# Masked cross-attention, layer norms and a top-2 mixture-of-experts feed-forward

A Trainium2 kernel in raw Bass, and a series of changes to it. Each change is traced through the code, then its result is given.

The first phase runs masked cross-attention per batch in slots of one 128-row tile: the PE transposes and multiplies, the scalar, vector and gpsimd engines split operands into high and low parts for three matmul passes, and `root_out` supplies `rstd` and `shift2` for the layer norms. The normalised rows go to `xn_dram`, and residual plus bias goes to `out`. The vector engine then builds routing tables in `work` and `resid` and a plan of 128-row expert tiles. In the second phase the gpsimd engine gathers each tile's rows, the PE runs the two expert layers in four chunks, `y_out` scales the result into `probs[:, 0, :]`, and an accumulating scatter adds it to `out`, while the sync engine loads the next expert's weights. All order between engines comes from counted semaphores, several of which are given a starting value by `sem_inc`.

## The inputs

The reference program's inputs, by name, type and shape:

~~~text
x: float32 [4, 512, 512]
ctx_2048: float32 [4, 512, 512]
mask_BxS2_bk0: bool [4, 512]
L0_ffn_router_weight: float32 [8, 512]
L0_ffn_w_in: float32 [8, 2048, 512]
L0_ffn_w_out: float32 [8, 512, 1024]
L0_ffn_bias: float32 [512]
~~~

## The kernel

This version passes the check below. Parts that the changes do not touch are left out, as marked.

~~~python
from contextlib import ExitStack
import concourse.bass as bass
from concourse import mybir
P = 128
F32 = mybir.dt.float32
F32R = mybir.dt.float32r
F16 = mybir.dt.float16
I32 = mybir.dt.int32
ALU = mybir.AluOpType
ACT = mybir.ActivationFunctionType
AX = mybir.AxisListType.X
TOP_K = 2
HI, LO = 0, 1
PASSES = ((HI, HI), (HI, LO), (LO, HI))
CHUNKS = 4
LN_EPS = 1e-5
NEG = -1e30
LOWEST = -3.0e38
def xattn_moe_kernel(nc, x, ctx_rows, ctx_cols, mask, router_cols, w_in, w_out, bias, out):
    T, D = x.shape
    B, M, _ = ctx_rows.shape
    E = router_cols.shape[1]
    KD = D // P
    KM = M // P
    TT = T // P
    TB = TT // B
    WI = w_in.shape[3]
    WO = w_out.shape[3]
    CF = WI // KD
    CG = CF // 2
    KS = CG // P
    SLOT_TILES = (TOP_K * T - E) // P + E
    ST1 = SLOT_TILES + 1
    SCALE = float(D) ** -0.5
    assert T % P == 0 and D == 512 and M == 512 and KS == 2 and TB == 4 and WO == KS * D
    xn_dram = nc.dram_tensor("xn_rows", (T, D), F32, kind="Internal").ap()
    with ExitStack() as ctx:
        def sb(name, shape, dt=F32):
            return ctx.enter_context(nc.sbuf_tensor(name, shape, dt))
        def sem(name):
            return ctx.enter_context(nc.semaphore(name))
        def sems(name, n):
            return [sem(f"{name}{i}") for i in range(n)]
        resid = sb("resid", [P, TT, D])
        win = sb("win", [P, 2, CHUNKS, WI], F32R)
# ... lines 46 to 49 left out
        rowsT = [sb(f"rowsT{i}", [P, 2, KD, P], F32R) for i in range(2)]
        work = sb("work", [P, 2, D])
        probs = sb("probs", [P, 2, D])
        gT = [sb(f"gT{i}", [P, 2, KS, P], F32R) for i in range(2)]
# ... lines 54 to 85 left out
        CTXW = 2 * 2 * KD * M
        def ctx_part(par, kind, part, k):
            off = kind * 2 * KD * M + part * KD * M + k * M
            return win_flat[:, bass.ds(par * CTXW + off, M)]
        probsT = [wout_flat[:, i * 2 * M:(i + 1) * 2 * M].rearrange("p (h k q) -> p h k q", h=2, k=KM)
                  for i in range(2)]
        MASK_AT = 4 * M
        mask_neg = wout_flat[:, MASK_AT:MASK_AT + 2 * M]
        ones_r = wout_flat[:, MASK_AT + 2 * M:MASK_AT + 2 * M + P]
        silus = [work[:, 0, i * CG:(i + 1) * CG] for i in range(2)]
        gated = [work[:, 1, i * CG:(i + 1) * CG] for i in range(2)]
        hot = resid[:].rearrange("p t d -> p (t d)")
        CT = TOP_K * TT
        lane_hot = hot[:, 0:CT * P].rearrange("p (q l) -> p q l", l=P)
        tile_hot = hot[:, CT * P:CT * (P + 3 * ST1)].rearrange("p (q i l) -> p q i l", i=3, l=ST1)
        tables = work[:].rearrange("p h d -> p (h d)").rearrange("p (i e t) -> p i e t", e=E, t=TT)
        (logits_et, both_et, before_et, upto_et, top1_et, top2_et, eq_et, _) = (tables[:, i, :, :] for i in range(8))
        small = rows[:, 1, 0:P]
        small_plan = rows[:, 1, P:P + E * ST1]
        plan_f = probs[0:1, 1, 0:7 * ST1].rearrange("p (i t) -> p i t", i=7)
        ctx_raw = [raw_in[:, 2, :].rearrange("p (k m) -> p k m", k=KD),
                   raw_in[:, 3, :].rearrange("p (k m) -> p k m", k=KD)]
        rows2 = raw_out[:, 0, :].rearrange("p (j d) -> p j d", j=2)
        rows2T = raw_out[:, 1, :].rearrange("p (j k q) -> p j k q", j=2, k=KD)
        mask_i = raw_out[:, 2, 0:M].bitcast(I32)
        bias_bc = raw_out[:, 3, M:2 * M]
        bank = [ctx.enter_context(nc.psum_tensor(f"bank{i}", [P, 512], F32)) for i in range(8)]
        b_rowsT = bank[0:2]
        b_scores = bank[2:4]
        b_probsT, b_rows2T, b_read, b_logits = bank[4:8]
        b_h = bank[0:4]
        b_gT = bank[4:6]
        b_xT, b_y = bank[6:8]
        x_in, x_rest, ctxT_in, ctxR_in, mask_in, router_in, bias_in, spare_zero = (sem(n) for n in (
            "x_in", "x_rest", "ctxT_in", "ctxR_in", "mask_in", "router_in", "bias_in", "spare_zero"))
        consts = sem("consts")
        stats, rs_in, rs_sqrt, rs_step, rstd_ready = (sem(n) for n in ("stats", "rs_in", "rs_sqrt", "rs_step", "rstd_ready"))
        rows_ready, rowsT_done, rowsT_hi, rowsT_lo = (sem(n) for n in ("rows_ready", "rowsT_done", "rowsT_hi", "rowsT_lo"))
        ctx_hi, ctx_ready = sems("ctx_hi", 2), sems("ctx_ready", 2)
        mask_done = sem("mask_done")
        scores_done, maxed, negmax, exp_done = (sem(n) for n in ("scores_done", "maxed", "negmax", "exp_done"))
        probsT_done, probsT_hi, probsT_lo, read_done = (sem(n) for n in ("probsT_done", "probsT_hi", "probsT_lo", "read_done"))
        norm_step, resid_done, mv2_done = sem("norm_step"), sem("resid_done"), sem("mv2_done")
        xn_stored = sems("xn_stored", 2)
        rows2_ready, rows2T_done, rows2T_copied, logits_done, biased, out_based = (
            sem(n) for n in ("rows2_ready", "rows2T_done", "rows2T_copied", "logits_done", "biased", "out_based"))
        route, gate_exp, chosen, counts_done, onehots, token_sum, tokens_ready, plan_ready = (
            sem(n) for n in ("route", "gate_exp", "chosen", "counts_done", "onehots", "token_sum", "tokens_ready", "plan_ready"))
        raw_sem = sems("raw", CHUNKS)
        win_hi, win_ready, wout_hi, wout_ready = (sems(n, CHUNKS) for n in ("win_hi", "win_ready", "wout_hi", "wout_ready"))
        idx_ready, gathered, xT_done, xT_hi, xT_ready = (sem(n) for n in ("idx_ready", "gathered", "xT_done", "xT_hi", "xT_ready"))
        h_ready, silu_done, g_done, gT_done, gT_hi, gT_ready = (
            sem(n) for n in ("h_ready", "silu_done", "g_done", "gT_done", "gT_hi", "gT_ready"))
        y_part, y_copied, idx_to_ready, y_added = sem("y_part"), sem("y_copied"), sem("idx_to_ready"), sem("y_added")
        order = sem("order")
        x_tiles = x.rearrange("(n p) d -> p n d", p=P)
        out_tiles = out[0:T, :].rearrange("(n p) d -> p n d", p=P)
        xn_tiles = xn_dram.rearrange("(n p) d -> p n d", p=P)
        def at(tensor, i):
            return tensor[:, bass.ds(i, 1), :].rearrange("p o d -> p (o d)")
        def col(tensor, i):
            return tensor[:, bass.ds(i, 1)]
        block = ctx.enter_context(nc.Block())
        def ctx_pieces(b, j, last=False):
            pieces = []
            if not last:
                pieces.append((0, b + 1, j))
            if j < TB // 2:
                pieces.append((1, b, j + KM // 2))
            elif not last:
                pieces.append((1, b + 1, j - TB // 2))
            return pieces
        @block.sync
        def _(sp):
            def load_ctx(kind, b):
                src = (ctx_cols, ctx_rows)[kind]
                sp.dma_start(ctx_raw[kind], src[bass.ds(b, 1), :, :].rearrange("o (k p) m -> p (o k) m", p=P)).then_inc(
                    (ctxT_in, ctxR_in)[kind], 16)
            def load_mask(b):
                sp.dma_start(mask_i, mask[bass.ds(b, 1), :].to_broadcast((P, M))).then_inc(mask_in, 16)
            def load_win(c, e, **kw):
                sp.dma_start(raw_in[:, c, :], w_in[bass.ds(e, 1), c, :, :].rearrange("o p w -> (o p) w"), **kw).then_inc(raw_sem[c], 16)
            def load_wout(c, e, **kw):
                sp.dma_start(raw_out[:, c, :], w_out[bass.ds(e, 1), c, :, :].rearrange("o p w -> (o p) w"), **kw).then_inc(raw_sem[c], 16)
            def store_batch(b):
                for j in range(TB):
                    n = TB * b + j
                    sp.wait_ge(rows2_ready, n + 1)
                    sp.sem_inc(order, 1)
                    sp.dma_start(at(xn_tiles, n), rows2[:, j % 2, :]).then_inc(xn_stored[j % 2], 16)
                sp.wait_ge(biased, TB * b + TB)
                sp.sem_inc(order, 1)
                sp.dma_start(out_tiles[:, bass.ds(TB * b, TB), :], resid[:, bass.ds(TB * b, TB), :]).then_inc(out_based, 16)
            for p in range(2):
                sp.sem_inc(xn_stored[p], 16)
            sp.dma_start(resid[:, 0:TB, :], x_tiles[:, 0:TB, :]).then_inc(x_in, 16)
            load_ctx(0, 0)
            load_mask(0)
            load_ctx(1, 0)
            sp.dma_start(resid[:, TB:TT, :], x_tiles[:, TB:TT, :]).then_inc(x_rest, 16)
            sp.dma_start(router[:], router_cols.rearrange("(k p) e -> p k e", p=P)).then_inc(router_in, 16)
            sp.dma_start(bias_bc, bias.to_broadcast((P, D))).then_inc(bias_in, 16)
            sp.wait_ge(consts, 2)
            sp.dma_start(out[T:T + P, :], work[:, 0, :]).then_inc(spare_zero, 16)
            for c in (0, 1):
                load_win(c, 0)
            def batch(b, first=False, last=False):
                if not last:
                    sp.wait_ge(ctx_ready[0], KD * b + KD)
                    sp.sem_inc(order, 1)
                    load_ctx(0, b + 1)
                    sp.wait_ge(mask_done, 2 * b + 2)
                    sp.sem_inc(order, 1)
                    load_mask(b + 1)
                    sp.wait_ge(ctx_ready[1], KM * b + KM)
                    sp.sem_inc(order, 1)
                    load_ctx(1, b + 1)
                if not first:
                    store_batch(b - 1)
            batch(0, first=True)
            with sp.Fori(1, B - 1) as b:
# ... lines 207 to 219 left out
                sp.wait_ge(raw_sem[c], 16)
                load_wout(c, 0)
            sp.wait_ge(plan_ready, 1)
            first = sp.snap(sp.value_load(plan[0:1, 0, 0:1], min_val=0, max_val=E - 1))
            for c in range(CHUNKS):
                sp.wait_ge(win_ready[c], 1)
                sp.wait_ge(wout_ready[c], 1)
                sp.sem_inc(order, 1)
                load_win(c, first, cond=(first != 0))
                load_wout(c, first, cond=(first != 0))
            with sp.Fori(0, SLOT_TILES) as t:
                live = sp.snap(sp.value_load(plan[0:1, 3, bass.ds(t, 1)], min_val=0, max_val=1))
                with sp.If(live != 0):
                    wanted = sp.snap(sp.value_load(plan[0:1, 2, bass.ds(t, 1)], min_val=0, max_val=1))
                    e = sp.snap(sp.value_load(nxt[0:1, bass.ds(t, 1)], min_val=0, max_val=E - 1))
                    split = sp.snap(t + 2)
                    for c in range(CHUNKS):
                        sp.wait_ge(wout_ready[c], split)
                        sp.sem_inc(order, 1)
                        sp.wait_ge(h_ready, 4 * t + c + 1)
                        sp.sem_inc(order, 1)
                        load_win(c, e, cond=(wanted != 0))
                        load_wout(c, e, cond=(wanted != 0))
            used = sp.snap(sp.value_load(in_use[0:1, 0:1], min_val=1, max_val=SLOT_TILES))
            loads = sp.snap(32 * used + 64)
            sp.wait_ge(y_added, 16 * used)
            sp.sem_inc(order, 1)
            for c in range(CHUNKS):
                sp.wait_ge(raw_sem[c], loads)
                sp.sem_inc(order, 1)
        @block.gpsimd
        def _(pool):
            pool.memset(ones[:], 1.0).then_inc(consts, 1)
            pool.memset(work[:, 0, :], 0.0).then_inc(consts, 1)
            pool.memset(mask_neg.bitcast(F32), 0.0).then_inc(consts, 1)
            pool.memset(ones_r.bitcast(F32), 1.0).then_inc(consts, 1)
            pool.memset(not_first[:], 1.0).then_inc(consts, 1)
            pool.wait_ge(consts, 5)
            pool.affine_select(ident[:], ones[:], pattern=[[-1, P]], compare_op=ALU.is_equal, fill=0.0,
                               base=0, channel_multiplier=1).then_inc(consts, 1)
            pool.affine_select(earlier[:], ones[:], pattern=[[1, P]], compare_op=ALU.is_gt, fill=0.0,
                               base=0, channel_multiplier=-1).then_inc(consts, 1)
            pool.memset(not_first[:, :, 0:1], 0.0).then_inc(consts, 1)
            for dst, pattern, base, per_partition in (
                    (lane_ids, [[1, P]], 0, 0), (falling, [[-1, E]], E, 0), (tile_starts, [[P, TT]], 0, 0),
                    (token_ids, [[P, TT]], 1, 1), (spare_row, [[0, 1]], T + 1, 1)):
                pool.iota(dst[:], pattern=pattern, base=base, channel_multiplier=per_partition,
                          allow_small_or_imprecise_dtypes=True).then_inc(consts, 1)
            def ctx_lo(kind, b, k):
                pool.wait_ge(ctx_hi[kind], KD * b + k + 1)
                pool.sem_inc(order, 1)
                pool.tensor_tensor(ctx_part(b % 2, kind, LO, k), ctx_raw[kind][:, k, :],
                                   ctx_part(b % 2, kind, HI, k), ALU.subtract).then_inc(ctx_ready[kind], 1)
            def add_bias(b, j):
                n = TB * b + j
                pool.wait_ge(rows2_ready, n + 1)
                pool.sem_inc(order, 1)
                pool.tensor_tensor(at(resid, n), at(resid, n), bias_bc, ALU.add).then_inc(biased, 1)
            def batch(b, first=False, last=False):
                for j in range(TB):
                    for piece in ctx_pieces(b, j, last):
                        ctx_lo(*piece)
                if not first:
                    for j in range(TB):
                        add_bias(b - 1, j)
            for k in range(KD):
                ctx_lo(0, 0, k)
            for k in range(KM // 2):
                ctx_lo(1, 0, k)
            pool.wait_ge(bias_in, 16)
            batch(0, first=True)
            with pool.Fori(1, B - 1) as b:
# ... lines 292 to 295 left out
            def lo_of(kind, c):
                dst, raw = ((win, raw_in), (wout, raw_out))[kind]
                return pool.tensor_tensor(dst[:, LO, c, :], raw[:, c, :], dst[:, HI, c, :], ALU.subtract)
            def wout_lo(c, r, flag):
                with pool.If(flag != 0):
                    pool.wait_ge(wout_hi[c], r + 1)
                    lo_of(1, c).then_inc(wout_ready[c], 1)
                with pool.Else():
                    pool.wait_ge(wout_hi[c], r + 1)
                    pool.wait_ge(wout_ready[c], r)
                    pool.sem_inc(order, 1)
                    pool.tensor_copy(sink_pool[:, c:c + 1], ones[:, 0:1]).then_inc(wout_ready[c], 1)
            def gather(t):
                pool.wait_ge(idx_ready, t + 1)
                pool.sem_inc(order, 1)
                pool.indirect_dma_start(rows[:, 0, :], None, xn_dram,
                                        bass.IndirectOffsetOnAxis(idx[:], 0)).then_inc(gathered, 16)
            for c in range(CHUNKS):
                pool.wait_ge(win_hi[c], 1)
                lo_of(0, c).then_inc(win_ready[c], 1)
            for c in range(CHUNKS):
                pool.wait_ge(wout_hi[c], 1)
                lo_of(1, c).then_inc(wout_ready[c], 1)
            for p in range(2):
                pool.wait_ge(xn_stored[p], 16 * (TT // 2) + 16)
            pool.wait_ge(out_based, 16 * B)
            pool.wait_ge(spare_zero, 16)
            pool.wait_ge(tokens_ready, 1)
            pool.tensor_copy(idx[:], token_of[:, 0:1]).then_inc(idx_ready, 1)
            gather(0)
            pool.wait_ge(plan_ready, 1)
            changed = pool.snap(pool.value_load(plan[0:1, 1, 0:1], min_val=0, max_val=1))
            for c in range(CHUNKS - 1):
                wout_lo(c, 1, changed)
            def tile(t):
                this_changed = pool.snap(pool.value_load(plan[0:1, 1, bass.ds(t, 1)], min_val=0, max_val=1))
                next_changed = pool.snap(pool.value_load(plan[0:1, 1, bass.ds(t + 1, 1)], min_val=0, max_val=1))
                pool.wait_ge(gathered, 16 * t + 16)
                pool.tensor_copy(idx[:], col(token_of, t + 1)).then_inc(idx_ready, 1)
                pool.wait_ge(xT_done, t + 1)
                gather(t + 1)
                wout_lo(CHUNKS - 1, t + 1, this_changed)
                for c in range(CHUNKS - 1):
                    wout_lo(c, t + 2, next_changed)
                pool.wait_ge(y_added, 16 * t)
                pool.tensor_copy(idx_to[:], col(target_of, t)).then_inc(idx_to_ready, 1)
                pool.wait_ge(idx_to_ready, t + 1)
                pool.wait_ge(y_copied, t + 2)
                pool.sem_inc(order, 1)
                pool.indirect_dma_start(out, bass.IndirectOffsetOnAxis(idx_to[:], 0), probs[:, 0, :], None,
                                        compute_op=ALU.add).then_inc(y_added, 16)
            with pool.Fori(0, SLOT_TILES) as t:
                live = pool.snap(pool.value_load(plan[0:1, 3, bass.ds(t, 1)], min_val=0, max_val=1))
                with pool.If(live != 0):
                    tile(t)
            used = pool.snap(pool.value_load(in_use[0:1, 0:1], min_val=1, max_val=SLOT_TILES))
            pool.wait_ge(gathered, 16 * used + 16)
        @block.tensor
        def _(pe):
            pe.sem_inc(rowsT_done, 2)
            pe.sem_inc(scores_done, 2)
            pe.sem_inc(probsT_done, 2)
# ... lines 358 to 361 left out
            pe.sem_inc(y_part, 2)
            pe.wait_ge(consts, 7)
            def transposes(dst, src, n):
                for k in range(n):
                    mm = pe.transpose(dst[:, k * P:(k + 1) * P], src[:, k * P:(k + 1) * P], ident[:])
                return mm
            def rows_turn(n, j):
                pe.wait_ge(rows_ready, n + 1)
                pe.wait_ge(rowsT_lo, n + 1)
                transposes(b_rowsT[j % 2], rows[:, j % 2, :], KD).then_inc(rowsT_done, 1)
# ... lines 372 to 385 left out
            def probs_turn(n, j):
                pe.wait_ge(exp_done, n + 3)
                pe.wait_ge(probsT_lo, n + 1)
                transposes(b_probsT, probs[:, j % 2, :], KM).then_inc(probsT_done, 1)
            def read(n, b, j):
                par = b % 2
                pe.wait_ge(ctx_ready[1], KM * b + KM)
                pe.wait_ge(probsT_lo, n + 2)
                pe.wait_ge(resid_done, n + 2)
                m = 0
                for k in range(KM):
                    for s, v in PASSES:
                        mm = pe.matmul(b_read[:], probsT[j % 2][:, s, k, :], ctx_part(par, 1, v, k),
                                       start=(m == 0), stop=(m == 3 * KM - 1))
                        m += 1
                mm.then_inc(read_done, 1)
            def rows2_turn(b, j):
                n = TB * b + j
                pe.wait_ge(rows2_ready, n + 1)
                pe.wait_ge(rows2T_copied, n + 1)
                transposes(b_rows2T, rows2[:, j % 2, :], KD).then_inc(rows2T_done, 1)
            def logits(b, j):
                n = TB * b + j
                pe.wait_ge(rows2T_copied, n + 2)
                for k in range(KD):
                    mm = pe.matmul(b_logits[:, bass.ds(n * E, E)], rows2T[:, j % 2, k, :], router[:, k, :],
                                   start=(k == 0), stop=(k == KD - 1))
                mm.then_inc(logits_done, 1)
            def slot(b, j, first=False, last=False):
# ... lines 415 to 430 left out
                if not first and j == 3:
                    logits(b - 1, 2)
                    rows2_turn(b - 1, 3)
                    logits(b - 1, 3)
            pe.wait_ge(router_in, 16)
            rows_turn(0, 0)
            for j in range(TB):
# ... lines 438 to 458 left out
            def x_turn(t):
                pe.wait_ge(gathered, 16 * t + 16)
                pe.wait_ge(xT_ready, t + 1)
                transposes(b_xT, rows[:, 0, :], KD).then_inc(xT_done, 1)
            def up(t, c):
                if c == 0:
                    pe.wait_ge(xT_ready, t + 2)
                pe.wait_ge(win_ready[c], t + 2)
                pe.wait_ge(g_done, 4 * t + c + 1)
                m = 0
                for k in range(KD):
                    for s, v in PASSES:
                        mm = pe.matmul(b_h[c][:], rowsT[0][:, s, k, :], win[:, v, c, k * CF:(k + 1) * CF],
                                       start=(m == 0), stop=(m == 3 * KD - 1))
                        m += 1
                mm.then_inc(h_ready, 1)
            def g_turn(t, c):
                pe.wait_ge(g_done, 4 * t + c + 5)
                pe.wait_ge(gT_ready, 4 * t + c + 1)
                transposes(b_gT[c % 2], gated[c % 2], KS).then_inc(gT_done, 1)
            def down(t, c):
                pe.wait_ge(gT_ready, 4 * t + c + 3)
                pe.wait_ge(wout_ready[c], t + 2)
                if c == 0:
                    pe.wait_ge(y_copied, t + 1)
                m = 0
                for k in range(KS):
                    for s, v in PASSES:
                        mm = pe.matmul(b_y[:], gT[c % 2][:, s, k, :], wout[:, v, c, k * D:(k + 1) * D],
                                       start=(c == 0 and m == 0), stop=(c == CHUNKS - 1 and m == 3 * KS - 1))
                        m += 1
                mm.then_inc(y_part, 1)
            def tile(t):
                up(t, 1)
                g_turn(t, 0)
                up(t, 2)
                g_turn(t, 1)
                down(t, 0)
                up(t, 3)
                g_turn(t, 2)
                down(t, 1)
                x_turn(t + 1)
                down(t, 2)
                g_turn(t, 3)
                up(t + 1, 0)
                down(t, 3)
# ... lines 505 to 507 left out
            with pe.Fori(0, SLOT_TILES) as t:
                live = pe.snap(pe.value_load(plan[0:1, 3, bass.ds(t, 1)], min_val=0, max_val=1))
                with pe.If(live != 0):
                    tile(t)
        @block.scalar
        def _(act):
            act.sem_inc(exp_done, 2)
            act.sem_inc(rows2T_copied, 1)
            def root(r, cols):
                act.wait_ge(rs_in, r + 1)
                act.activation(ve[:, 1, cols], ve[:, 0, cols], ACT.Sqrt).then_inc(rs_sqrt, 1)
            def ctx_hi_of(kind, b, k):
                act.wait_ge((ctxT_in, ctxR_in)[kind], 16 * b + 16)
                act.activation(ctx_part(b % 2, kind, HI, k), ctx_raw[kind][:, k, :], ACT.Copy).then_inc(ctx_hi[kind], 1)
            def split_ctx(b, j, first, last):
                for kind, of, k in ctx_pieces(b, j, last):
                    if kind == 0:
                        act.wait_ge(scores_done, TB * b + 2)
                    elif j >= 2:
                        act.wait_ge(read_done, TB * b + 2)
                    elif not first:
                        act.wait_ge(read_done, TB * b - TB + 2)
                    ctx_hi_of(kind, of, k)
            def rows_hi(n, j):
                act.wait_ge(rowsT_done, n + 3)
                act.wait_ge(scores_done, n + 1)
                act.activation(rowsT[j % 2][:, HI, :, :].rearrange("p k q -> p (k q)"), b_rowsT[j % 2][:], ACT.Copy).then_inc(rowsT_hi, 1)
            def exps(n, j):
                act.wait_ge(negmax, n + 1)
                act.wait_ge(probsT_done, n + 1)
                act.activation(probs[:, j % 2, :], b_scores[j % 2][:], ACT.Exp, bias=smax[:, j, 1:2], scale=SCALE,
                               accum_out=smax[:, j, 2:3]).then_inc(exp_done, 1)
            def probs_hi(n, j):
                act.wait_ge(probsT_done, n + 3)
                act.wait_ge(read_done, n + 1)
                act.activation(probsT[j % 2][:, HI, :, :].rearrange("p k q -> p (k q)"), b_probsT[:], ACT.Copy).then_inc(probsT_hi, 1)
            def normalise2(b, j):
                n = TB * b + j
                act.wait_ge(rstd_ready, 2 * b + 6)
                act.wait_ge(rows2T_done, n + 1)
                act.wait_ge(xn_stored[j % 2], 32 * b + 16 * (j // 2) + 16)
                act.activation(rows2[:, j % 2, :], at(resid, n), ACT.Identity, bias=shift2[:, j:j + 1],
                               scale=rstd[:, j:j + 1]).then_inc(rows2_ready, 1)
            def rows2_copy(b, j):
                n = TB * b + j
                act.wait_ge(rows2T_done, n + 3)
                act.wait_ge(logits_done, n + 1)
                act.activation(rows2T[:, j % 2, :, :].rearrange("p k q -> p (k q)"), b_rows2T[:], ACT.Copy).then_inc(rows2T_copied, 1)
            def slot(b, j, first=False, last=False):
                n = TB * b + j
                if not (last and j == TB - 1):
                    rows_hi(n + 1, j + 1)
                if j == 2:
                    root(b + 1, slice(TB, 2 * TB) if first else slice(0, TB) if last else slice(0, 2 * TB))
                if not first and j == 2:
                    normalise2(b - 1, 0)
# ... lines 564 to 600 left out
            def hi_of(kind, c):
                dst, raw = ((win, raw_in), (wout, raw_out))[kind]
                return act.activation(dst[:, HI, c, :], raw[:, c, :], ACT.Copy)
            def split(kind, c, r, flag, used=None):
                done = (win_hi, wout_hi)[kind][c]
                with act.If(flag != 0):
                    if used is not None:
                        act.wait_ge(*used)
                    act.wait_ge(raw_sem[c], 32 * r + 32)
                    hi_of(kind, c).then_inc(done, 1)
                with act.Else():
                    act.wait_ge(done, r)
                    act.copy(sink_act[:, kind * CHUNKS + c:kind * CHUNKS + c + 1], ones[:, 0:1]).then_inc(done, 1)
            def win_split(c, t, flag):
                split(0, c, t + 1, flag, (h_ready, 4 * t + c - 3))
            def wout_split(c, t, flag):
                split(1, c, t + 1, flag, (y_part, 4 * t + c - 1))
            def x_hi(t):
                act.wait_ge(xT_done, t + 1)
                act.activation(rowsT[0][:, HI, :, :].rearrange("p k q -> p (k q)"), b_xT[:], ACT.Copy).then_inc(xT_hi, 1)
            def silu(t, c):
                act.wait_ge(h_ready, 4 * t + c + 1)
                act.wait_ge(g_done, 4 * t + c + 3)
                act.activation(silus[c % 2], b_h[c][:, 0:CG], ACT.Silu).then_inc(silu_done, 1)
            def g_hi(t, c):
                act.wait_ge(gT_done, 4 * t + c + 3)
                act.wait_ge(y_part, 4 * t + c + 1)
                act.activation(gT[c % 2][:, HI, :, :].rearrange("p k q -> p (k q)"), b_gT[c % 2][:, 0:CG], ACT.Copy).then_inc(gT_hi, 1)
            def tile(t):
                silu(t, 1)
                g_hi(t, 0)
                next_changed = act.snap(act.value_load(plan[0:1, 1, bass.ds(t + 1, 1)], min_val=0, max_val=1))
                win_split(0, t + 1, next_changed)
                silu(t, 2)
                g_hi(t, 1)
                win_split(1, t + 1, next_changed)
                this_changed = act.snap(act.value_load(plan[0:1, 1, bass.ds(t, 1)], min_val=0, max_val=1))
                wout_split(CHUNKS - 1, t, this_changed)
                silu(t, 3)
                g_hi(t, 2)
                win_split(2, t + 1, next_changed)
                act.wait_ge(h_ready, 4 * t + 4)
                x_hi(t + 1)
                wout_split(0, t + 1, next_changed)
                g_hi(t, 3)
                silu(t + 1, 0)
                win_split(3, t + 1, next_changed)
                wout_split(1, t + 1, next_changed)
                wout_split(2, t + 1, next_changed)
# ... lines 650 to 655 left out
            act.wait_ge(plan_ready, 1)
            changed = act.snap(act.value_load(plan[0:1, 1, 0:1], min_val=0, max_val=1))
            split(0, 0, 1, changed)
            x_hi(0)
            for c in (1, 2, 3):
                split(0, c, 1, changed)
            silu(0, 0)
            for c in range(CHUNKS - 1):
                split(1, c, 1, changed)
            with act.Fori(0, SLOT_TILES) as t:
                live = act.snap(act.value_load(plan[0:1, 3, bass.ds(t, 1)], min_val=0, max_val=1))
                with act.If(live != 0):
                    tile(t)
        @block.vector
        def _(dve):
            dve.sem_inc(rowsT_lo, 2)
            dve.sem_inc(probsT_lo, 1)
            dve.sem_inc(resid_done, 2)
            dve.sem_inc(g_done, 4)
            dve.sem_inc(gT_ready, 2)
            dve.sem_inc(xT_ready, 1)
            dve.sem_inc(y_copied, 1)
            FIRST, SECOND, BOTH = slice(TB, 2 * TB), slice(0, TB), slice(0, 2 * TB)
            def stats1(b, js):
                for j in js:
                    n = TB * b + j
                    dve.bn_stats(bn1[:, j, :], at(resid, n)).then_inc(stats, 1)
                dve.wait_ge(stats, 2 * TB * b + 2 * js[0] + 2)
                if not (isinstance(b, int) and b == 0):
                    dve.wait_ge(rows_ready, TB * b - TB + js[-1] + 1)
                dve.sem_inc(order, 1)
                for j in js:
                    dve.bn_aggr(mvs[:, TB + j, :], bn1[:, j, :]).then_inc(stats, 1)
            def root_in(r, cols):
                dve.tensor_scalar(ve[:, 0, cols], mvs[:, cols, 1], LN_EPS, None, ALU.add).then_inc(rs_in, 1)
            def root_out(r, cols, second):
                n = cols
                dve.wait_ge(rs_sqrt, r + 1)
                dve.reciprocal(ve[:, 2, n], ve[:, 1, n]).then_inc(rs_step, 1)
                dve.wait_ge(rs_step, 4 * r + 1)
# ... lines 696 to 700 left out
                dve.wait_ge(rs_step, 4 * r + 4)
                dve.tensor_tensor(rstd[:, n], ve[:, 2, n], ve[:, 3, n], ALU.mult).then_inc(rstd_ready, 1)
                dve.wait_ge(rstd_ready, 2 * r + 1)
                if second:
                    dve.scalar_tensor_tensor(out=shift2[:], in0=mvs[:, 0:TB, 0], scalar=-1.0, in1=rstd[:, 0:TB],
                                             op0=ALU.mult, op1=ALU.mult).then_inc(rstd_ready, 1)
                    dve.wait_ge(rstd_ready, 2 * r + 2)
                else:
                    dve.sem_inc(rstd_ready, 1)
            def normalise(n, j):
                dve.wait_ge(rowsT_done, n + 1)
                dve.tensor_scalar(rows[:, j % 2, :], at(resid, n), mvs[:, TB + j, 0:1],
                                  rstd[:, TB + j:TB + j + 1], ALU.subtract, ALU.mult).then_inc(rows_ready, 1)
            def rows_lo(n, j):
                dve.wait_ge(rowsT_hi, n + 1)
                hl = rowsT[j % 2]
                dve.tensor_tensor(hl[:, LO, :, :].rearrange("p k q -> p (k q)"), b_rowsT[j % 2][:],
                                  hl[:, HI, :, :].rearrange("p k q -> p (k q)"), ALU.subtract).then_inc(rowsT_lo, 1)
            def mask_row(b):
                dve.wait_ge(mask_in, 16 * b + 16)
                dve.tensor_scalar(mask_neg[0:1, bass.ds((b % 2) * M, M)], mask_i[0:1, :], -1.0, -NEG / SCALE,
                                  ALU.add, ALU.mult).then_inc(mask_done, 1)
                dve.tensor_reduce(valid[:, bass.ds(b, 1)], mask_i, AX, ALU.max).then_inc(mask_done, 1)
            def row_max(n, j):
                dve.wait_ge(scores_done, n + 3)
                dve.tensor_reduce(smax[:, j, 0:1], b_scores[j % 2][:], AX, ALU.max).then_inc(maxed, 1)
                dve.wait_ge(maxed, n + 1)
                dve.tensor_scalar(smax[:, j, 1:2], smax[:, j, 0:1], -SCALE, None, ALU.mult).then_inc(negmax, 1)
            def probs_lo(n, j):
                dve.wait_ge(probsT_hi, n + 1)
                dve.tensor_tensor(probsT[j % 2][:, LO, :, :].rearrange("p k q -> p (k q)"), b_probsT[:],
                                  probsT[j % 2][:, HI, :, :].rearrange("p k q -> p (k q)"), ALU.subtract).then_inc(probsT_lo, 1)
            def residual(n, b, j):
# ... lines 734 to 741 left out
                dve.wait_ge(resid_done, n + 3)
                dve.sem_inc(order, 1)
                dve.bn_stats(bn2[:, j, :], at(resid, n)).then_inc(norm_step, 1)
                dve.wait_ge(norm_step, 3 * n + 3)
                dve.sem_inc(order, 1)
                dve.bn_aggr(mvs[:, j, :], bn2[:, j, :]).then_inc(mv2_done, 1)
            def slot(b, j, first=False, last=False):
# ... lines 749 to 760 left out
                if not last and j < 2:
                    if j == 0:
                        dve.wait_ge(x_rest, 16)
                        dve.sem_inc(order, 1)
                    stats1(b + 1, (2 * j, 2 * j + 1))
                if j == 1:
# ... lines 767 to 771 left out
                if j == 3 and not last:
                    mask_row(b + 1)
            dve.wait_ge(consts, 3)
            dve.wait_ge(x_in, 16)
            stats1(0, (0, 1))
            stats1(0, (2, 3))
# ... lines 778 to 797 left out
            steps = [0]
            def step(ins):
                ins.then_inc(route, 1)
                steps[0] += 1
                dve.wait_ge(route, steps[0])
            def by_expert(table):
                return table.rearrange("p e t -> p t e")
            def per_tile(a):
                return a.unsqueeze(1).to_broadcast((P, E, TT))
            def per_expert(a):
                return a.unsqueeze(2).to_broadcast((P, E, TT))
            def flat(a):
                return a.rearrange("p e t -> p (e t)")
            max1, max2, first1, first2, gate_sum = (small[:, i * TT:(i + 1) * TT] for i in range(5))
            n_tiles, ends, starts = (small[:, 5 * TT + i * E:5 * TT + (i + 1) * E] for i in range(3))
            dve.wait_ge(logits_done, TT + 2)
            dve.wait_ge(consts, 13)
            dve.wait_ge(spare_zero, 16)
            step(dve.tensor_copy(by_expert(logits_et), b_logits[:, 0:TT * E].rearrange("p (t e) -> p t e", e=E)))
            def pick(top, first, most):
                step(dve.tensor_reduce(most, by_expert(logits_et), AX, ALU.max))
                step(dve.tensor_tensor(eq_et, logits_et, per_tile(most), ALU.is_equal))
                step(dve.tensor_tensor(eq_et, eq_et, per_expert(falling[:]), ALU.mult))
                step(dve.tensor_reduce(first, by_expert(eq_et), AX, ALU.max))
                step(dve.tensor_tensor(top, per_expert(falling[:]), per_tile(first), ALU.is_equal))
            pick(top1_et, first1, max1)
            step(dve.tensor_scalar(eq_et, top1_et, 2.0, -1.0, ALU.mult, ALU.add))
            step(dve.scalar_tensor_tensor(out=logits_et, in0=eq_et, scalar=LOWEST, in1=logits_et, op0=ALU.mult, op1=ALU.min))
            pick(top2_et, first2, max2)
            step(dve.tensor_tensor(both_et, top1_et, top2_et, ALU.add))
            step(dve.tensor_tensor_scan(flat(upto_et), flat(not_first[:]), flat(both_et), 0.0, ALU.mult, ALU.add))
            dve.tensor_tensor(before_et, upto_et, both_et, ALU.subtract).then_inc(chosen, 1)
            dve.tensor_tensor(gate_in[:], max2, max1, ALU.subtract).then_inc(gate_exp, 1)
            dve.wait_ge(gate_exp, 2)
            step(dve.tensor_scalar(gate_sum, gate_out[:], 1.0, None, ALU.add))
# ... lines 833 to 851 left out
            def per_choice(a, n):
                return a.rearrange("p c t -> p (c t)").unsqueeze(2).to_broadcast((P, CT, n))
# ... lines 854 to 887 left out
            def win_lo(c, r, flag):
                with dve.If(flag != 0):
                    dve.wait_ge(win_hi[c], r + 1)
                    dve.tensor_tensor(win[:, LO, c, :], raw_in[:, c, :], win[:, HI, c, :], ALU.subtract).then_inc(win_ready[c], 1)
                with dve.Else():
                    dve.wait_ge(win_hi[c], r + 1)
                    dve.wait_ge(win_ready[c], r)
                    dve.tensor_copy(sink_dve[:, c:c + 1], ones[:, 0:1]).then_inc(win_ready[c], 1)
            def x_lo(t):
                dve.wait_ge(xT_hi, t + 1)
                dve.tensor_tensor(rowsT[0][:, LO, :, :].rearrange("p k q -> p (k q)"), b_xT[:],
                                  rowsT[0][:, HI, :, :].rearrange("p k q -> p (k q)"), ALU.subtract).then_inc(xT_ready, 1)
            def product(t, c):
                dve.wait_ge(silu_done, 4 * t + c + 1)
                dve.wait_ge(gT_done, 4 * t + c + 1)
                dve.tensor_tensor(gated[c % 2], b_h[c][:, CG:CF], silus[c % 2], ALU.mult).then_inc(g_done, 1)
            def g_lo(t, c):
                dve.wait_ge(gT_hi, 4 * t + c + 1)
                dve.tensor_tensor(gT[c % 2][:, LO, :, :].rearrange("p k q -> p (k q)"), b_gT[c % 2][:, 0:CG],
                                  gT[c % 2][:, HI, :, :].rearrange("p k q -> p (k q)"), ALU.subtract).then_inc(gT_ready, 1)
            def y_out(t):
                dve.wait_ge(y_part, 4 * t + CHUNKS + 2)
                dve.wait_ge(y_added, 16 * t)
                dve.sem_inc(order, 1)
                dve.tensor_scalar(probs[:, 0, :], b_y[:], col(gate_of, t), None, ALU.mult).then_inc(y_copied, 1)
            def tile(t):
                next_changed = dve.snap(dve.value_load(plan[0:1, 1, bass.ds(t + 1, 1)], min_val=0, max_val=1))
                for c in (1, 2, 3):
                    product(t, c)
                    g_lo(t, c - 1)
                    win_lo(c - 1, t + 2, next_changed)
                x_lo(t + 1)
                g_lo(t, 3)
                product(t + 1, 0)
                y_out(t)
                win_lo(3, t + 2, next_changed)
            dve.wait_ge(plan_ready, 1)
            changed = dve.snap(dve.value_load(plan[0:1, 1, 0:1], min_val=0, max_val=1))
            win_lo(0, 1, changed)
            x_lo(0)
# ... lines 928 to 930 left out
            with dve.Fori(0, SLOT_TILES) as t:
                live = dve.snap(dve.value_load(plan[0:1, 3, bass.ds(t, 1)], min_val=0, max_val=1))
                with dve.If(live != 0):
                    tile(t)
def kernel(x, ctx_2048, mask_BxS2_bk0, L0_ffn_router_weight, L0_ffn_w_in, L0_ffn_w_out, L0_ffn_bias):
# ... lines 936 to 938 left out
    B, S, D = x.shape
    E, H = L0_ffn_w_out.shape[0], L0_ffn_w_out.shape[2]
    CG = H // CHUNKS
# ... lines 942 to 955 left out
    aps = [nc.dram_tensor(name, a.shape, mybir.dt.from_np(a.dtype), kind="ExternalInput").ap()
           for name, a in arrays.items()]
    out = nc.dram_tensor("out", (B * S + P, D), F32, kind="ExternalOutput").ap()
# ... lines 959 to 962 left out
~~~

## The check

Each version is built for the chip and then run in the instruction-level simulator with its race detector on. The run must end, and the outputs must be finite and agree with the reference within bounds. A version can fail by a data race (a PSUM bank conflict among them), a semaphore race, a deadlock, NaN or inf, wrong values, a read of memory that it has not written, or a refusal by the build. The simulator fills memory that was never written with NaN and refuses most reads of bytes that still belong to an earlier tile.

## Change 1, to the kernel above

~~~diff
--- before.py
+++ after.py
@@ -116,8 +116,8 @@
         b_h = bank[0:4]
         b_gT = bank[4:6]
         b_xT, b_y = bank[6:8]
-        x_in, x_rest, ctxT_in, ctxR_in, mask_in, router_in, bias_in, spare_zero = (sem(n) for n in (
-            "x_in", "x_rest", "ctxT_in", "ctxR_in", "mask_in", "router_in", "bias_in", "spare_zero"))
+        x_in, x_rest, ctxT_in, ctxR_in, mask_in, router_in, bias_in = (sem(n) for n in (
+            "x_in", "x_rest", "ctxT_in", "ctxR_in", "mask_in", "router_in", "bias_in"))
         consts = sem("consts")
         stats, rs_in, rs_sqrt, rs_step, rstd_ready = (sem(n) for n in ("stats", "rs_in", "rs_sqrt", "rs_step", "rstd_ready"))
         rows_ready, rowsT_done, rowsT_hi, rowsT_lo = (sem(n) for n in ("rows_ready", "rowsT_done", "rowsT_hi", "rowsT_lo"))
@@ -185,8 +185,6 @@
             sp.dma_start(resid[:, TB:TT, :], x_tiles[:, TB:TT, :]).then_inc(x_rest, 16)
             sp.dma_start(router[:], router_cols.rearrange("(k p) e -> p k e", p=P)).then_inc(router_in, 16)
             sp.dma_start(bias_bc, bias.to_broadcast((P, D))).then_inc(bias_in, 16)
-            sp.wait_ge(consts, 2)
-            sp.dma_start(out[T:T + P, :], work[:, 0, :]).then_inc(spare_zero, 16)
             for c in (0, 1):
                 load_win(c, 0)
             def batch(b, first=False, last=False):
@@ -242,7 +240,7 @@
                         load_wout(c, e, cond=(wanted != 0))
             used = sp.snap(sp.value_load(in_use[0:1, 0:1], min_val=1, max_val=SLOT_TILES))
             loads = sp.snap(32 * used + 64)
-            sp.wait_ge(y_added, 16 * used)
+            sp.wait_ge(y_added, 16 * used + 16)
             sp.sem_inc(order, 1)
             for c in range(CHUNKS):
                 sp.wait_ge(raw_sem[c], loads)
@@ -255,6 +253,7 @@
             pool.memset(ones_r.bitcast(F32), 1.0).then_inc(consts, 1)
             pool.memset(not_first[:], 1.0).then_inc(consts, 1)
             pool.wait_ge(consts, 5)
+            pool.dma_start(out[T:T + P, :], work[:, 0, :]).then_inc(y_added, 16)
             pool.affine_select(ident[:], ones[:], pattern=[[-1, P]], compare_op=ALU.is_equal, fill=0.0,
                                base=0, channel_multiplier=1).then_inc(consts, 1)
             pool.affine_select(earlier[:], ones[:], pattern=[[1, P]], compare_op=ALU.is_gt, fill=0.0,
@@ -319,7 +318,7 @@
             for p in range(2):
                 pool.wait_ge(xn_stored[p], 16 * (TT // 2) + 16)
             pool.wait_ge(out_based, 16 * B)
-            pool.wait_ge(spare_zero, 16)
+            pool.wait_ge(y_added, 16)
             pool.wait_ge(tokens_ready, 1)
             pool.tensor_copy(idx[:], token_of[:, 0:1]).then_inc(idx_ready, 1)
             gather(0)
@@ -337,7 +336,7 @@
                 wout_lo(CHUNKS - 1, t + 1, this_changed)
                 for c in range(CHUNKS - 1):
                     wout_lo(c, t + 2, next_changed)
-                pool.wait_ge(y_added, 16 * t)
+                pool.wait_ge(y_added, 16 * t + 16)
                 pool.tensor_copy(idx_to[:], col(target_of, t)).then_inc(idx_to_ready, 1)
                 pool.wait_ge(idx_to_ready, t + 1)
                 pool.wait_ge(y_copied, t + 2)
@@ -812,7 +811,7 @@
             n_tiles, ends, starts = (small[:, 5 * TT + i * E:5 * TT + (i + 1) * E] for i in range(3))
             dve.wait_ge(logits_done, TT + 2)
             dve.wait_ge(consts, 13)
-            dve.wait_ge(spare_zero, 16)
+            dve.wait_ge(y_added, 16)
             step(dve.tensor_copy(by_expert(logits_et), b_logits[:, 0:TT * E].rearrange("p (t e) -> p t e", e=E)))
             def pick(top, first, most):
                 step(dve.tensor_reduce(most, by_expert(logits_et), AX, ALU.max))
~~~

The change issues the zero store to the spare rows of out from the gpsimd queue, counts it on y_added instead of spare_zero, and raises some y_added waits by 16. Two things are to be checked: whether the zero store has finished reading work[:, 0, :] before the routing tables overwrite it, and whether y_out overwrites probs[:, 0, :] only after the previous tile's scatter has completed.

Five `pool.memset` lines add 1 each to consts, the second one clearing `work[:, 0, :]`, and `pool.wait_ge(consts, 5)` stands ahead of the new `dma_start`. The gpsimd engine then holds at `pool.wait_ge(y_added, 16)` before its tile loop, so no scatter can add to y_added until the store's 16 have landed. `dve.wait_ge(y_added, 16)` therefore means the whole zero store, and it precedes the first write to `logits_et`.

In y_out, 16 * t is now met by the zero store and t - 1 scatters, so scatter t - 1 needs another order. The gpsimd queue issues it before gather(t + 1). `x_turn(t + 1)` waits for gathered at 16t + 32, all t + 2 gathers, ahead of `down(t, 2)`; y_out(t) needs y_part at 4t + 6, every down of tile t.

The Trainium skill, "DMA: Bandwidth & Descriptors", states that only one SWDGE queue is allocated, that all 16 engines post a SWDGE increment, and that on one queue of an engine a completed later descriptor means earlier ones have finished reading. Scatter t - 1 has read `probs[:, 0, :]` before y_out(t) writes it.

Verdict: it passes the check.

Result: the version passed the check.

## Change 2, on top of change 1

~~~diff
--- before.py
+++ after.py
@@ -232,9 +232,10 @@
                     e = sp.snap(sp.value_load(nxt[0:1, bass.ds(t, 1)], min_val=0, max_val=E - 1))
                     split = sp.snap(t + 2)
                     for c in range(CHUNKS):
+                        h = sp.snap(4 * t + c + 1)
                         sp.wait_ge(wout_ready[c], split)
-                        sp.sem_inc(order, 1)
-                        sp.wait_ge(h_ready, 4 * t + c + 1)
+                        sp.wait_ge(win_ready[c], split)
+                        sp.wait_ge(h_ready, h)
                         sp.sem_inc(order, 1)
                         load_win(c, e, cond=(wanted != 0))
                         load_wout(c, e, cond=(wanted != 0))
@@ -906,7 +907,7 @@
                                   gT[c % 2][:, HI, :, :].rearrange("p k q -> p (k q)"), ALU.subtract).then_inc(gT_ready, 1)
             def y_out(t):
                 dve.wait_ge(y_part, 4 * t + CHUNKS + 2)
-                dve.wait_ge(y_added, 16 * t)
+                dve.wait_ge(y_added, 16 * t + 16)
                 dve.sem_inc(order, 1)
                 dve.tensor_scalar(probs[:, 0, :], b_y[:], col(gate_of, t), None, ALU.mult).then_inc(y_copied, 1)
             def tile(t):
~~~

The change raises the y_added wait in y_out by 16, and in the sync engine's tile loop adds a win_ready wait, snaps the h_ready count and drops one order increment. Two things are to be checked: whether win_ready[c] reaches split without needing a load issued after that wait, and whether y_out's count covers the zero store and every earlier scatter from probs[:, 0, :].

win_ready[c] is raised to r + 1 by `win_lo(c, r, ...)`, so split = t + 2 stands for r = t + 1, which the vector engine runs before its tile(t). That step needs win_hi[c] at t + 2, whose split, when its flag is set, waits for raw_sem[c] at 32t + 64. The opening loads give 32, the loads of `first` 32, and trips 0 to t - 1 give 32t, which makes 32t + 64 in all. Trip t's own loads are not needed. Moreover `up(t, c)`, which delivers h_ready 4t + c + 1, itself holds at `pe.wait_ge(win_ready[c], t + 2)`, so the h_ready wait already required this count. `h` has the same value as before, and one `sem_inc(order, 1)` still stands between the waits and `load_win`.

In the version it starts from, the zero store puts 16 on y_added and each scatter adds 16. y_out(t) now waits for 16t + 16: the store and scatters 0 to t - 1. In the unchanged kernel y_out's 16 * t stood for the same scatters, and scatter t - 1 still waits for y_copied at t + 1, which y_out(t - 1) supplies, so the count is reachable. Scatter t waits for y_copied at t + 2, after y_out(t), and cannot fill it early. `probs[:, 0, :]` is free when overwritten.

Verdict: it passes the check.

Result: the version passed the check.

## Change 3, to the kernel above

~~~diff
--- before.py
+++ after.py
@@ -242,7 +242,7 @@
                         load_wout(c, e, cond=(wanted != 0))
             used = sp.snap(sp.value_load(in_use[0:1, 0:1], min_val=1, max_val=SLOT_TILES))
             loads = sp.snap(32 * used + 64)
-            sp.wait_ge(y_added, 16 * used)
+            sp.wait_ge(y_added, 16 * used + 16)
             sp.sem_inc(order, 1)
             for c in range(CHUNKS):
                 sp.wait_ge(raw_sem[c], loads)
@@ -337,7 +337,7 @@
                 wout_lo(CHUNKS - 1, t + 1, this_changed)
                 for c in range(CHUNKS - 1):
                     wout_lo(c, t + 2, next_changed)
-                pool.wait_ge(y_added, 16 * t)
+                pool.wait_ge(y_added, 16 * t + 16)
                 pool.tensor_copy(idx_to[:], col(target_of, t)).then_inc(idx_to_ready, 1)
                 pool.wait_ge(idx_to_ready, t + 1)
                 pool.wait_ge(y_copied, t + 2)
@@ -543,7 +543,7 @@
                 act.activation(probsT[j % 2][:, HI, :, :].rearrange("p k q -> p (k q)"), b_probsT[:], ACT.Copy).then_inc(probsT_hi, 1)
             def normalise2(b, j):
                 n = TB * b + j
-                act.wait_ge(rstd_ready, 2 * b + 6)
+                act.wait_ge(rstd_ready, 2 * b + 5)
                 act.wait_ge(rows2T_done, n + 1)
                 act.wait_ge(xn_stored[j % 2], 32 * b + 16 * (j // 2) + 16)
                 act.activation(rows2[:, j % 2, :], at(resid, n), ACT.Identity, bias=shift2[:, j:j + 1],
@@ -675,6 +675,7 @@
             dve.sem_inc(gT_ready, 2)
             dve.sem_inc(xT_ready, 1)
             dve.sem_inc(y_copied, 1)
+            dve.sem_inc(y_added, 16)
             FIRST, SECOND, BOTH = slice(TB, 2 * TB), slice(0, TB), slice(0, 2 * TB)
             def stats1(b, js):
                 for j in js:
@@ -907,7 +908,7 @@
                                   gT[c % 2][:, HI, :, :].rearrange("p k q -> p (k q)"), ALU.subtract).then_inc(gT_ready, 1)
             def y_out(t):
                 dve.wait_ge(y_part, 4 * t + CHUNKS + 2)
-                dve.wait_ge(y_added, 16 * t)
+                dve.wait_ge(y_added, 16 * t + 16)
                 dve.sem_inc(order, 1)
                 dve.tensor_scalar(probs[:, 0, :], b_y[:], col(gate_of, t), None, ALU.mult).then_inc(y_copied, 1)
             def tile(t):
~~~

The change has the vector engine add 16 to y_added at its start, raises the y_added waits by 16, and lowers normalise2's rstd_ready count by one. Two things are to be checked: whether each y_added wait on sync, gpsimd and vector still stands for the same completed scatters, and whether shift2 is fully written by root_out before normalise2 reads it.

`dve.sem_inc(y_added, 16)` stands among the vector engine's opening increments, ahead of every wait there, and each scatter adds 16 more. By count alone, n completed scatters would leave y_added at 16n + 16. The gpsimd and vector waits are 16 * t + 16, which is n = t, and the sync wait is 16 * used + 16, which is n = used. Scatter t is issued only after y_copied reaches t + 2, that is after y_out(t), so its increments cannot fill y_out(t)'s count. By count alone, the three waits stand for the same scatters as with the lower start.

rstd_ready takes two increments per `root_out`: 2r + 1 with the write of `rstd`, then, when `second` is true, 2r + 2 with the write of `shift2`. The scalar engine calls `normalise2(b - 1, 0)` after `root(b + 1, ...)`, so normalise2(b, j) uses r = b + 2, and its wait 2b + 5 is 2r + 1. The vector engine starts writing `shift2` at that same count, through `dve.wait_ge(rstd_ready, 2 * r + 1)`.

For b = 0 both are released at 5 while the finished write is 6. The activation reads `shift2` as bias with nothing ordering it behind the write: a data race.

Verdict: it fails with a data race.

Result: the version failed with a data race.

~~~text
RaceCondition: Single-core race (core 0)
READ(shift2) without proper synchronization with prior op WRITE(shift2) which is DVE instruction #100, but this READ is only synchronized with DVE instructions through #99.
Prior Instruction I-3234 : DVE TensorScalarPtr wait:S[rstd_ready]>=R[DVE_tmp_3231] out=[dt.float32@shift2_set:[[4, 128], [1, 4]]] in=[dt.float32@mvs_set:[[16, 128], [2, 4]], -1, dt.float32@rstd_set:[[8, 128], [1, 4]]] op0=AluOpType.mult reverse0=False op1=AluOpType.mult reverse1=False apply_transpose=False is_tensor_scalar_addr=False is_scalar_tensor_tensor=True is_tensor_tensor_scan=False negate_second_output=False  update:S[rstd_ready]++1
[cut]
~~~
